# A change to a kernel

A Trainium2 kernel in Tile. Each change is traced through the code before it is run; then its result is given, and at the end why.

## The inputs

From the reference program:

~~~python
kernel_name = 'mk_adj_preln_d1_adj_64_e09971'
def setup_inputs(seed: int = 0):
    np.random.seed(seed)
    _w = jnp.asarray
    def _rec_inputs():
        import jax
        import jax.numpy as jnp
        _gk = jax.random.key(seed)
        x = -0.001547 + 1.001 * jax.random.normal(jax.random.fold_in(_gk, 1), (16, 1024, 64), jnp.float32)
        _a = jax.random.bernoulli(jax.random.fold_in(_gk, 2), 0.00390625, (16, 1024, 1024))
        _a = jnp.logical_or(_a, jnp.swapaxes(_a, -1, -2))
        _a = jnp.logical_or(_a, jnp.eye(1024, dtype=bool))
        _af = _a.astype(jnp.float32)
        adj = _af
        _nm = jnp.ones((16, 1024), dtype=bool)
        nodemask = _nm
        return x, adj, nodemask
    x, adj, nodemask = _rec_inputs()
    def _L0_gnn_setup():
        import jax, jax.numpy as jnp
        import numpy as np
        B, N, C, H = (8, 512, 64, 128)
        T, K = (10, 2)
        TAUS = (0.25, 0.5, 0.75)
        WTS = (0.25, 0.5, 0.25)
        EPS_GIN = 0.0
        AVG_DEG = 32.0
        key = jax.random.key(seed)
        ks = jax.random.split(key, 6)
        x = jax.random.normal(ks[0], (B, N, C), jnp.float32)
        u = jax.random.uniform(ks[1], (B, N, N))
        a = u < AVG_DEG / N
        adj = jnp.maximum(a, jnp.swapaxes(a, 1, 2)).astype(jnp.float32)
        mask = jax.random.bernoulli(ks[2], 0.9, (B, N))
        W1 = jax.random.normal(ks[3], (C, H), jnp.float32) / np.float32(np.sqrt(C))
        b1 = jnp.zeros((H,), jnp.float32)
        W2 = jax.random.normal(ks[4], (H, C), jnp.float32) / np.float32(np.sqrt(H))
        b2 = jnp.zeros((C,), jnp.float32)
        return {'x': x, 'adj': adj, 'mask': mask, 'W1': W1, 'b1': b1, 'W2': W2, 'b2': b2}
    _L0_gnn_all = _L0_gnn_setup()
    _L0_gnn_in = {k: v for k, v in _L0_gnn_all.items() if k in ('W1', 'b1', 'W2', 'b2', )}
    del _L0_gnn_all
    return {
        "x": x,
        "adj": adj,
        "nodemask": nodemask,
        "L0_gnn_W1": _L0_gnn_in["W1"],
        "L0_gnn_b1": _L0_gnn_in["b1"],
        "L0_gnn_W2": _L0_gnn_in["W2"],
        "L0_gnn_b2": _L0_gnn_in["b2"],
    }
~~~

## The kernel

This version passes the check below. Parts that the changes do not touch are left out, as marked.

~~~python
from contextlib import ExitStack
from itertools import chain
import concourse.bass as bass
import concourse.tile as tile
from concourse import mybir
from concourse._compat import with_exitstack
F32 = mybir.dt.float32
F16 = mybir.dt.float16
BF16 = mybir.dt.bfloat16
FP8 = mybir.dt.float8e4
FP8W = mybir.dt.float8e5
I32 = mybir.dt.int32
# ... lines 13 to 15 left out
OP = mybir.AluOpType
AX = mybir.AxisListType
P = 128
N = 1024
C = 64
H = 128
NT = N // P
HALF = 512
# ... lines 24 to 26 left out
NB = 32
NSEL = 6
FIELDS = ((0, 11), (11, 11), (22, 10))
CAP = 24
# ... lines 31 to 47 stand in the diff
    tc: tile.TileContext,
    x: bass.AP,
    adj: bass.AP,
    nodemask: bass.AP,
# ... lines 52 to 55 left out
    cbf: bass.AP,
    cf32: bass.AP,
    ci32: bass.AP,
    out: bass.AP,
):
    nc = tc.nc
    B = x.shape[0]
    assert B % 2 == 0 and x.shape[1:] == (N, C)
    cst = ctx.enter_context(tc.tile_pool(name="cst", bufs=1))
    wk = ctx.enter_context(tc.tile_pool(name="wk", bufs=2))
    psum = ctx.enter_context(tc.tile_pool(name="psum", bufs=1, space=bass.MemoryType.PSUM))
    dram = ctx.enter_context(tc.tile_pool(name="dram", bufs=2, space=bass.MemoryType.DRAM))
    kb = cst.tile([P, BF_AT], BF16, name="kb")
    nc.sync.dma_start(out=kb, in_=cbf[:, :BF_AT])
    kf = cst.tile([P, F32_AT], F32, name="kf")
# ... lines 71 to 73 left out
    (ident16, diff, same, fld0, fld1, fld2, prefix, magic, ones) = (
        kb[:, n * P:(n + 1) * P] for n in range(9)
    )
    fields = (fld0, fld1, fld2)
    iq = kb[:, 9 * P:10 * P]
    ident32 = kf[:, 0:P]
    pick = kf[:, P:P + 124]
    shift = ki[:, 0:1]
    one_i = ki[:, 1:2]
    iota_i = wk.tile([P, N], I32, name="iota_i", tag="skey", bufs=2)
    nc.gpsimd.iota(iota_i, pattern=[[1, N]], base=0, channel_multiplier=0)
    iota = cst.tile([P, N], F16, name="iota")
    nc.vector.tensor_copy(iota, iota_i)
    w1 = cst.tile([C, H], F32, name="w1")
    nc.sync.dma_start(out=w1, in_=W1)
    w2 = cst.tile([H, C], F32, name="w2")
    nc.sync.dma_start(out=w2, in_=W2)
    b1c = cst.tile([H, 1], F32, name="b1c")
    nc.sync.dma_start(out=b1c, in_=b1[:, None])
    b2r = cst.tile([1, C], F32, name="b2r")
    nc.sync.dma_start(out=b2r, in_=b2[None, :])
    ones_r = cst.tile([1, P], F32, name="ones_r")
# ... lines 96 to 108 left out
    def prep_pair(pr):
        xt = wk.tile([P, NT, 2, C], F32, name="xt")
# ... lines 111 to 114 left out
        rows = xt.rearrange("p t b c -> p (t b) c")
# ... lines 116 to 126 left out
        nc.scalar.activation(var, var, AF.Sqrt, bias=eps, scale=1.0 / C)
# ... lines 128 to 134 left out
        for half in range(2):
            tp = psum.tile([P, 4, P], F32, name="tp", tag="pk", bufs=2)
# ... lines 137 to 156 left out
        key, idx = ht, iota
        for s, pairs in exchanges():
# ... lines 159 to 179 left out
        rest = key
# ... lines 181 to 189 left out
        key = wk.tile([P, N], F32, name="kp", tag="skey", bufs=2)
        nc.vector.scalar_tensor_tensor(key, idx, float(N), iota, OP.mult, OP.add)
        yield
        for s, pairs in exchanges():
# ... lines 194 to 204 left out
        for half in range(2):
            tp = psum.tile([P, 4, P], F32, name="tp", tag="pk", bufs=2)
# ... lines 207 to 220 left out
            at = wk.tile([P, N], F32, name="at")
            nc.sync.dma_start(out=at, in_=at_batch(adj, b).rearrange("o n m -> (o n) m")[t * P:(t + 1) * P, :])
            ne = wk.tile([P, N], BF16, name="ne")
# ... lines 224 to 229 left out
            rk = wk.tile([P, N], F16, name="rk")
# ... lines 231 to 238 left out
            first = wk.tile([P, 1], F32, name="first")
# ... lines 240 to 264 left out
        for n, (lo, bits) in enumerate(FIELDS):
# ... lines 266 to 278 left out
    def main(b, background):
# ... lines 280 to 290 left out
        coef = wk.tile([P, 2, NSEL, HALF], BF16, name="coef", bufs=1)
        for half in range(2):
# ... lines 293 to 296 left out
            last = wk.tile([P, HALF], F32, name="last", bufs=1)
# ... lines 298 to 302 left out
                lo = wk.tile([P, HALF], I32, name="lo", tag="qi", bufs=2)
# ... lines 304 to 309 left out
        agg = []
        for half in range(2):
# ... lines 312 to 367 left out
            at = psum.tile([P, HALF], F32, name="place")
# ... lines 369 to 387 left out
        st = {}
# ... lines 389 to 409 left out
        res = wk.tile([P, NT, C], F32, name="res")
        for half in range(2):
            o = wk.tile([C, HALF], F32, name="o", bufs=1)
            nc.scalar.copy(o, agg[half])
            hp = psum.tile([P, HALF], F32, name="hp", tag="pk", bufs=2)
            nc.tensor.matmul(hp, w1, o, start=True, stop=True)
            h1 = wk.tile([P, HALF], F32, name="h1", bufs=1)
            nc.scalar.activation(h1, hp, AF.Relu, bias=b1c)
            yp = psum.tile([P, 4, C], F32, name="yp", tag="pk", bufs=2)
# ... lines 419 to 426 left out
    def drain(gen):
        for _ in gen:
            pass
    with tc.For_i(0, B, 2) as first:
        first_b.append(first)
        drain(prep_pair(0))
        for b in range(2):
            drain(prep_batch(b))
            main(b, iter(()))
@with_exitstack
def list_layer(
# ... lines 438 to 446 left out
    cbf: bass.AP,
    cf32: bass.AP,
    out: bass.AP,
    flag: bass.AP,
):
    nc = tc.nc
    B = x.shape[0]
    assert x.shape[1:] == (N, C)
    cst = ctx.enter_context(tc.tile_pool(name="cst", bufs=1))
# ... lines 456 to 471 stand in the diff
    nc.gpsimd.iota(iota_i, pattern=[[1, N]], base=0, channel_multiplier=0)
    iota = cst.tile([P, N], F16, name="iota")
    nc.vector.tensor_copy(iota, iota_i)
    w1 = cst.tile([P, H], F32, name="w1")
    for n in range(2):
        nc.sync.dma_start(out=w1[n * C:(n + 1) * C], in_=W1)
    w2 = cst.tile([H, C], F32, name="w2")
    nc.sync.dma_start(out=w2, in_=W2)
    b1c = cst.tile([H, 1], F32, name="b1c")
    nc.sync.dma_start(out=b1c, in_=b1[:, None])
    b2r = cst.tile([1, C], F32, name="b2r")
    nc.sync.dma_start(out=b2r, in_=b2[None, :])
    ones_r = cst.tile([1, P], F32, name="ones_r")
    nc.vector.memset(ones_r, 1.0)
    eps = cst.tile([P, 1], F32, name="eps")
    nc.vector.memset(eps, EPS)
    quarter = cst.tile([P, 1], F32, name="quarter")
    nc.vector.memset(quarter, 0.25)
    mask = cst.tile([P, B, NT], F32, name="mask")
# ... lines 491 to 503 stand in the diff
        for t in range(NT):
            at = wk.tile([P, N], F32, name="at", bufs=2)
            nc.sync.dma_start(out=at, in_=adj[b, t * P:(t + 1) * P, :])
# ... lines 507 to 513 stand in the diff
                        tp[:, s], sg[:, m * P:(m + 1) * P], ident16, start=(s == 0), stop=(s == 3 and t // 4 != n),
                        skip_group_check=True,
                    )
                if t // 4 == n:
                    nc.tensor.matmul(tp[:, t % 4], minus16, ident16, start=False, stop=True, skip_group_check=True)
                nc.scalar.activation(
# ... lines 520 to 531 stand in the diff
        nc.vector.tensor_scalar(many, nb, 10.0, None, OP.is_gt)
        nc.vector.tensor_scalar(sk, sk, 1, None, OP.logical_shift_right)
        nc.vector.tensor_tensor(many, many, mask[:, b], OP.mult)
        bias = wk.tile([P, NT], F32, name="bias")
        nc.vector.tensor_scalar(bias, sk, -1.5, -2047.0, OP.mult, OP.add)
        half = wk.tile([P, NT], F32, name="half")
        nc.vector.tensor_scalar(half, sk, 0.5, 1.0, OP.mult, OP.add)
        nc.vector.tensor_tensor(half, half, many, OP.mult)
        nc.vector.tensor_scalar(half, half, 1.0, None, OP.subtract)
        nbs[b] = bias, half
        yield 1.4
# ... lines 543 to 569 stand in the diff
    def keep(b):
        ne, rem = neT.pop(b), rems.pop(b)
        for t in range(NT):
# ... lines 573 to 579 stand in the diff
                    at = (4 * n + s) * P
                    nc.tensor.matmul(kp[:, s], rem[:, t, at:at + P], minus, start=False, stop=(s == 3))
                nc.scalar.activation(kept[:, 4 * n:4 * n + 4], kp, AF.Relu, saturate=False)
            code = psum.tile([P, NT, 33], F32, name="code", tag="code", bufs=2)
            for s in range(NT):
                nc.tensor.matmul(
                    code[:, s], kept[:, s], nibble, start=(s == 0), stop=(s == NT - 1), skip_group_check=True
                )
            nc.scalar.copy(pack[:, t, :KEYS], code.rearrange("p s k -> p (s k)"))
            yield 0.1
    def order(b):
        num = wk.tile([P, NT], F32, name="num")
        nc.vector.tensor_reduce(num, pack[:, :, :KEYS].rearrange("p t (s k) -> p t s k", k=33)[:, :, :, 32], AX.X, OP.add)
        nc.vector.tensor_scalar(over[:, 0, b], num, float(CAP - 1), None, OP.subtract)
        nc.vector.tensor_scalar(num, num, float(CAP - 1), None, OP.min)
        shape = [P, NT, CAP]
# ... lines 596 to 601 left out
        ps = psum.tile([P, NT + 1, CAP], F32, name="ps", tag="misc")
        for t in range(NT):
            nc.tensor.matmul(
                ps, ones16, more[:, t:t + 1].to_broadcast([P, NT + 1, CAP]), start=(t == 0), stop=False
            )
        for t in range(NT - 1):
            nc.tensor.matmul(
                ps[:, t + 1:NT], ones16, same[:, t:t + 1].to_broadcast([P, NT - 1 - t, CAP]),
                start=False, stop=False,
            )
        nc.tensor.matmul(ps[:, :NT], before16, same, start=False, stop=True)
        at = wk.tile(shape, F32, name="at_e", bufs=1)
# ... lines 614 to 620 stand in the diff
        numP = wk.tile([P, NT], F32, name="numP")
# ... lines 622 to 627 stand in the diff
            nc.vector.tensor_scalar(perm[:, t], iota, place_f[:, t:t + 1], None, OP.is_equal)
            yield 0.45
        perms[b] = perm, numP
# ... lines 631 to 644 stand in the diff
            for at in range(lo, hi, 8):
                nc.vector.max(keys[:, at:at + 8], left)
                if at + 8 < hi:
                    nc.vector.match_replace(rest, keys[:, at:at + 8], left, 0.0)
                    left = rest
            yield 0.45 * (hi - lo) / 4 - 0.45
        kI = wk.tile([P, PASSED[-1]], I32, name="kI")
        nc.vector.tensor_copy(kI, keys)
        at = wk.tile([P, PASSED[-1]], I32, name="at_i")
        nc.vector.tensor_scalar(at, kI, 255, None, OP.bitwise_and)
        nc.vector.tensor_scalar(at, at, -4, 1021, OP.mult, OP.add)
        cand = wk.tile([P, 4, PASSED[-1]], F32, name="cand", bufs=1)
        for e in range(4):
            bit = wk.tile([P, PASSED[-1]], I32, name="bit")
            nc.vector.tensor_scalar(bit, kI, 11 - e, 1, OP.logical_shift_right, OP.bitwise_and)
            nc.vector.scalar_tensor_tensor(cand[:, e], at, float(e), bit, OP.add, OP.mult)
        yield 3.0
        for k in range(NT):
            lo, hi = PASSED[k], PASSED[k + 1]
            left = cand[:, :, lo:hi]
            for at in range(lo, hi, 8):
                nc.vector.max(found[:, at:at + 8], left)
# ... lines 667 to 683 stand in the diff
        yield 1.5
    def weights(coef, num, n, top):
        at4 = wk.tile([P, n, 4], F32, name=f"at4_{n}")
        nc.vector.tensor_tensor(
            at4, num[:, :, None].to_broadcast([P, n, 4]), tau4[:, None, :].to_broadcast([P, n, 4]), OP.mult
        )
        hat = wk.tile([P, n, top, 4], F32, name=f"hat_{n}", bufs=1)
        nc.vector.tensor_tensor(
            hat, at4[:, :, None, :].to_broadcast([P, n, top, 4]),
            place[:, None, :top, None].to_broadcast([P, n, top, 4]), OP.subtract,
        )
        nc.scalar.activation(hat, hat, AF.Abs)
        nc.scalar.activation(hat, hat, AF.Relu, bias=quarter, scale=-0.25)
        nc.vector.tensor_reduce(coef, hat, AX.X, OP.add)
# ... lines 698 to 709 stand in the diff
        nc.scalar.activation(sq, h, AF.Square)
        var = wk.tile([P, NT], F32, name="var")
        nc.vector.tensor_reduce(var, sq, AX.X, OP.add)
        nc.scalar.activation(var, var, AF.Sqrt, bias=eps, scale=1.0 / C)
        nc.vector.reciprocal(var, var)
# ... lines 715 to 720 stand in the diff
        tables[b] = dram.tile([1 + N, C], F32, name="htab", bufs=4)
        for tab in (tables[b], group_tab[grp][at]):
# ... lines 723 to 746 stand in the diff
    def let_go(held):
        if held < 0.8:
# ... lines 749 to 864 stand in the diff
            done += cost / total
            while side is not None and spent / side_total < done:
                got = next(side, None)
                if got is None:
                    side = None
                else:
                    spent += got
        for _ in side or ():
            pass
    def both(*gens):
        gens = list(gens)
        while gens:
            for g in list(gens):
                got = next(g, None)
                if got is None:
# ... lines 880 to 887 stand in the diff
    def drain(*gens):
# ... lines 889 to 919 stand in the diff
    nc.tensor.matmul(fp, worst, ones_col(cst, nc), start=True, stop=True)
    nc.vector.tensor_scalar(flag, fp, 0.0, None, OP.is_gt)
def ones_col(pool, nc):
# ... lines 923 to 930 stand in the diff
    while p < size:
        k = p
        while k >= 1:
            for j in range(k % p, size - k, 2 * k):
                for i in range(min(k, size - j - k)):
                    if (i + j) // (2 * p) == (i + j + k) // (2 * p) and i + j + k < n:
                        pairs.append((i + j, i + j + k))
            k //= 2
        p *= 2
    return pairs
# ... lines 941 to 946 left out
def network(n, outs):
    text = SHORT.get(n)
    pairs = [(int(a, 16), int(b, 16)) for a, b in zip(text[::2], text[1::2])] if text else batcher(n)
    live, used = set(outs), []
    for a, b in reversed(pairs):
        if a in live or b in live:
# ... lines 953 to 959 stand in the diff
    tc: tile.TileContext,
    x: bass.AP,
    adj: bass.AP,
# ... lines 963 to 967 left out
    cbf: bass.AP,
    cf32: bass.AP,
    ci32: bass.AP,
    out: bass.AP,
):
# ... lines 973 to 975 left out
    full = tc.nc.values_load(flag[0:1, 0:1], min_val=0, max_val=1)
    with tc.If(full > 0):
        dense_layer(tc, x, adj, nodemask, W1, b1, W2, b2, cbf, cf32, ci32, out)
def constants():
# ... lines 980 to 984 left out
    mats = [
# ... lines 986 to 990 left out
        block * float(1 << 23),
        np.ones((P, P)),
        np.broadcast_to(mm, (P, P)),
    ]
    cbf = np.concatenate([np.asarray(a, np.float32) for a in mats], 1).astype(ml_dtypes.bfloat16)
    pick = np.arange(124)[None, :] - 60 == np.arange(P)[:, None] // NB
    cf32 = np.concatenate([np.eye(P), pick], 1).astype(np.float32)
    pos = np.arange(P) % NB
    inside = sum(np.where((pos >= lo) & (pos < lo + bits), pos - lo, 0) for lo, bits in FIELDS)
    ci32 = np.stack([30 - inside, np.ones(P)], 1).astype(np.int32)
    upper = 1.0 * (k < m) + 2048.0 * (k == m)
    nibble = sum(2.0 ** (11 - e) * (np.arange(P)[:, None] == 4 * np.arange(32)[None, :] + e) for e in range(4))
# ... lines 1003 to 1021 stand in the diff
    import numpy as np
    import concourse.bacc as bacc
    from concourse.bass_utils import run_bass_kernel_spmd
    cbf, cf32, ci32 = constants()
    given = {
        "x": x, "adj": adj, "nodemask": np.asarray(nodemask).view(np.uint8),
        "w1": L0_gnn_W1, "b1": L0_gnn_b1, "w2": L0_gnn_W2, "b2": L0_gnn_b2,
        "cbf": cbf, "cf32": cf32, "ci32": ci32,
# ... lines 1030 to 1032 left out
    for name, a in given.items():
        a = np.ascontiguousarray(a)
        arrays[f"in_{name}_dram"] = a
        args.append(nc.dram_tensor(f"in_{name}_dram", a.shape, mybir.dt.from_np(a.dtype), kind="ExternalInput").ap())
    args.append(nc.dram_tensor("out_dram", tuple(x.shape), F32, kind="ExternalOutput").ap())
# ... lines 1038 to 1041 left out
~~~

## The check

Each version is built for the chip and then run in the instruction-level simulator with its race detector on. The run must end, and the outputs must be finite and agree with the reference within bounds. A version can fail by a data race, a semaphore race, a deadlock, NaN or inf, wrong values, a read of memory that it has not written, or a refusal by the build. The simulator fills memory that was never written with NaN and refuses most reads of bytes that still belong to an earlier tile. Tile gives a tile its slot at its first write; tiles of one tag take their slots in the order in which the code first writes them, while other ready work may be reordered; a deadlock over slots is found when the kernel is built.

## Change 1, to the kernel above

~~~diff
--- before.py
+++ after.py
@@ -31,17 +31,24 @@
 TOP = 19
 CAPS = (13, 11, 11, 10, 9, 8, 7, 6)
 CLASSES = (((0,), 13), ((1, 2, 3), 11), ((4, 5), 9), ((6, 7), 7))
+LEAST = (8, 4, 4, 4, 4, 4, 0, 0)
 MANY = 10
 FEW = 32
 GROUP = 8
 KEYS = NT * 33
 PASSED = (0, 24, 40, 56, 72, 80, 88, 96, 104)
 BIG = 3.0e38
+FIRST = CAPS[0] - 1
+OWN = KEYS
+VALUES = OWN + 3
+PACKED = VALUES + 3 * C
 BF_AT = 10 * P
-BF_COLS = 11 * P + 33
+FP8_PARTS = (0, P, 2 * P, 3 * P, 4 * P, 4 * P + 33, 4 * P + 48)
+BF_PARTS = (0, P, 2 * P, 3 * P, 4 * P, 4 * P + PACKED, 4 * P + PACKED + NT, 4 * P + PACKED + 3 * NT)
 F32_AT = P + 124
-F32_PARTS = (0, P, P + 4, P + 4 + TOP, P + 28 + TOP, P + 36 + TOP, P + 44 + TOP, P + 44 + TOP + GROUP // 4)
-F32_COLS = F32_PARTS[-1]
+F32_PARTS = [0]
+for width in (P, 4, TOP, CAP, NT, NT, NT, GROUP // 4, GROUP // 4):
+    F32_PARTS.append(F32_PARTS[-1] + width)
 @with_exitstack
 def dense_layer(
     ctx: ExitStack,
@@ -456,16 +463,19 @@
     wk = ctx.enter_context(tc.tile_pool(name="wk", bufs=2))
     psum = ctx.enter_context(tc.tile_pool(name="psum", bufs=1, space=bass.MemoryType.PSUM))
     dram = ctx.enter_context(tc.tile_pool(name="dram", bufs=2, space=bass.MemoryType.DRAM))
-    kb = cst.tile([P, BF_COLS], BF16, name="kb")
-    nc.sync.dma_start(out=kb, in_=cbf[:, BF_AT:BF_AT + BF_COLS])
-    ident16, ones16, base = kb[:, 0:P], kb[:, P:2 * P], kb[0:1, 2 * P:2 * P + KEYS + 1]
-    minus16, before16 = kb[:, 5 * P:6 * P], kb[:, 6 * P:7 * P]
-    kw = cst.tile([P, 4 * P + 33], FP8W, name="kw")
-    nc.vector.tensor_copy(kw, kb[:, 7 * P:11 * P + 33], saturate=False)
-    plus, minus, upper, full, nibble = (*(kw[:, n * P:(n + 1) * P] for n in range(4)), kw[:, 4 * P:])
-    kf = cst.tile([P, F32_COLS], F32, name="kf")
-    nc.sync.dma_start(out=kf, in_=cf32[:, F32_AT:F32_AT + F32_COLS])
-    ident32, tau4, place, desc, cap, row, shift = (
+    raw = wk.tile([P, FP8_PARTS[-1]], BF16, name="raw", tag="sg")
+    nc.sync.dma_start(out=raw, in_=cbf[:, BF_AT:BF_AT + FP8_PARTS[-1]])
+    kw = cst.tile([P, FP8_PARTS[-1]], FP8W, name="kw")
+    nc.vector.tensor_copy(kw, raw, saturate=False)
+    plus, minus, upper, full, nibble, one = (kw[:, lo:hi] for lo, hi in zip(FP8_PARTS, FP8_PARTS[1:]))
+    kb = cst.tile([P, BF_PARTS[-1]], BF16, name="kb")
+    nc.sync.dma_start(out=kb, in_=cbf[:, BF_AT + FP8_PARTS[-1]:])
+    ident16, ones16, minus16, before16, base, blocks, own2 = (
+        kb[:, lo:hi] for lo, hi in zip(BF_PARTS, BF_PARTS[1:])
+    )
+    kf = cst.tile([P, F32_PARTS[-1]], F32, name="kf")
+    nc.sync.dma_start(out=kf, in_=cf32[:, F32_AT:F32_AT + F32_PARTS[-1]])
+    ident32, tau4, place, desc, cap, least, row, shift, out_row = (
         kf[:, lo:hi] for lo, hi in zip(F32_PARTS, F32_PARTS[1:])
     )
     iota_i = wk.tile([P, N], I32, name="iota_i", tag="at", bufs=2)
@@ -491,13 +501,14 @@
     mu = wk.tile([P, B, NT], U8, name="mu", bufs=1)
     nc.sync.dma_start(out=mu, in_=nodemask.rearrange("b (t p) -> p b t", p=P))
     nc.vector.tensor_copy(mask, mu)
-    over = cst.tile([P, 2, B, NT], F32, name="over")
-    place_of = cst.tile([P, B, NT], I32, name="place_of")
+    over = cst.tile([P, 3, B, NT], F32, name="over")
+    mask2 = cst.tile([P, B, NT], F32, name="mask2")
+    node = cst.tile([P, B, NT], F32, name="node")
     neT, nbs, rems, perms = {}, {}, {}, {}
-    pack = cst.tile([P, NT, KEYS + 1], F16, name="pack")
-    nc.vector.tensor_scalar(pack[:, :, KEYS], row, 1.0, None, OP.add)
-    lists, coefs, tables, ys = {}, {}, {}, {}
-    group_idx, group_num, group_tab = {}, {}, {}
+    pack = cst.tile([P, NT, PACKED], BF16, name="pack")
+    nc.vector.tensor_copy(pack[:, :, OWN:OWN + 2], own2.rearrange("p (t k) -> p t k", k=2))
+    lists, owns, coefs, tables = {}, {}, {}, {}
+    group_idx, group_own, group_num, group_mask, group_tab, counts = {}, {}, {}, {}, {}, {}
     def load(b):
         ne = wk.tile([P, NT, N], FP8, name="ne", bufs=2)
         neT[b] = ne
@@ -507,7 +518,7 @@
             sg = wk.tile([P, N], BF16, name="sg")
             nc.scalar.activation(sg, at, AF.Sign)
             for n in range(2):
-                tp = psum.tile([P, 4, P], F32, name="tp", tag="mx", bufs=4)
+                tp = psum.tile([P, 4, P], F32, name="tp", tag="mx", bufs=3)
                 for s in range(4):
                     m = 4 * n + s
                     nc.tensor.matmul(
@@ -520,12 +531,17 @@
                     ne[:, 4 * n:4 * n + 4, t * P:(t + 1) * P], tp, AF.Relu, saturate=False
                 )
             yield 0.1
+        cnt = wk.tile([NT, N], BF16, name="cnt", bufs=1)
+        counts[b] = cnt
+        for n in range(2):
+            cols = slice(n * HALF, (n + 1) * HALF)
+            cp = psum.tile([NT, HALF], F32, name="cp", tag="mx", bufs=3)
+            for s in range(NT):
+                nc.tensor.matmul(cp, one[:, 7 - s:15 - s], ne[:, s, cols], start=(s == 0), stop=(s == NT - 1))
+            nc.scalar.copy(cnt[:, cols], cp)
         nb = psum.tile([P, NT], F32, name="nb", tag="misc")
         for t in range(NT):
-            for s in range(NT):
-                nc.tensor.matmul(
-                    nb[:, t:t + 1], ne[:, s, t * P:(t + 1) * P], full[:, 0:1], start=(s == 0), stop=(s == NT - 1)
-                )
+            nc.tensor.matmul(nb[:, t:t + 1], cnt[:, t * P:(t + 1) * P], ones16[0:NT, 0:1], start=True, stop=True)
         sk = wk.tile([P, NT], I32, name="sk")
         nc.vector.tensor_scalar(sk, nb, 1.0, None, OP.add)
         many = wk.tile([P, NT], F32, name="many")
@@ -543,27 +559,23 @@
     def drop(b):
         ne = neT[b]
         bias, half = nbs.pop(b)
+        cnt = counts.pop(b)
         rem = wk.tile([P, NT, N], BF16, name="rem", tag="wide", bufs=1)
         rems[b] = rem
         for t in range(NT):
             ts = slice(t * P, (t + 1) * P)
             dist = wk.tile([P, N], F16, name="dist")
             for n in range(2):
-                rk = psum.tile([P, HALF], F32, name="rk", tag="mx", bufs=4)
-                last = 4 * n + 3
-                for s in range(last + 1):
-                    lo = max(s - 4 * n, 0)
-                    if s >= 4 * n:
-                        nc.tensor.matmul(
-                            rk[:, lo * P:(lo + 1) * P], ne[:, s, ts], upper,
-                            start=(s == 0), stop=(s == last), skip_group_check=True,
-                        )
-                        lo += 1
-                    if lo < 4:
-                        nc.tensor.matmul(
-                            rk[:, lo * P:], ne[:, s, ts], full[:, None, :].to_broadcast([P, 4 - lo, P]),
-                            start=(s == 0 and n == 1), stop=False, skip_group_check=True,
-                        )
+                rk = psum.tile([P, HALF], F32, name="rk", tag="mx", bufs=3)
+                nc.tensor.matmul(
+                    rk, cnt[:, ts], blocks[0:NT, 4 * n:4 * n + 4, None].to_broadcast([NT, 4, P]), start=True, stop=False,
+                    skip_group_check=True,
+                )
+                for s in range(4):
+                    nc.tensor.matmul(
+                        rk[:, s * P:(s + 1) * P], ne[:, 4 * n + s, ts], upper, start=False, stop=(s == 3),
+                        skip_group_check=True,
+                    )
                 nc.scalar.activation(dist[:, n * HALF:(n + 1) * HALF], rk, AF.Abs, bias=bias[:, t:t + 1])
             nc.vector.tensor_scalar(rem[:, t], dist, half[:, t:t + 1], None, OP.is_equal)
             yield 0.5
@@ -573,7 +585,7 @@
             ts = slice(t * P, (t + 1) * P)
             kept = wk.tile([P, NT, P], FP8, name="kept")
             for n in range(2):
-                kp = psum.tile([P, 4, P], F32, name="kp", tag="mx", bufs=4)
+                kp = psum.tile([P, 4, P], F32, name="kp", tag="mx", bufs=3)
                 nc.tensor.matmul(kp, plus, ne[:, 4 * n:4 * n + 4, ts], start=True, stop=False)
                 nc.tensor.matmul(kp, minus, rem[:, 4 * n:4 * n + 4, ts], start=False, stop=False)
                 for s in range(4):
@@ -614,7 +626,7 @@
         nc.vector.tensor_tensor(at, ps[:, :NT], same, OP.mult)
         place_f = wk.tile([P, NT], F32, name="place_f")
         nc.vector.tensor_reduce(place_f, at, AX.X, OP.add)
-        nc.vector.tensor_scalar(place_of[:, b], place_f, float(N - 1), 0.0, OP.min, OP.max)
+        nc.vector.scalar_tensor_tensor(mask2[:, b], place_f, float(FEW), mask[:, b], OP.is_ge, OP.mult)
         nc.vector.tensor_tensor(
             at, ps[:, NT:].to_broadcast(shape), row[:, :, None].to_broadcast(shape), OP.is_le
         )
@@ -622,6 +634,7 @@
         nc.vector.tensor_reduce(numP, at[:, :, 1:], AX.X, OP.add)
         nc.vector.tensor_scalar(numP, numP, -1.0, float(CAP - 1), OP.mult, OP.add)
         nc.vector.tensor_tensor(over[:, 1, b], numP, cap, OP.subtract)
+        nc.vector.tensor_tensor(over[:, 2, b], least, numP, OP.subtract)
         yield 2.2
         perm = wk.tile([P, NT, N], BF16, name="perm", tag="wide", bufs=1)
         for t in range(NT):
@@ -631,14 +644,15 @@
     def collect(b):
         perm, numP = perms.pop(b)
         keys = wk.tile([P, PASSED[-1]], F32, name="keys")
-        found = wk.tile([P, PASSED[-1] + NT], F32, name="found")
+        found = wk.tile([P, PASSED[-1] + 1], F32, name="found")
+        st = wk.tile([P, NT, PACKED - OWN], BF16, name="st", bufs=1)
         for k in range(NT):
-            flat = psum.tile([P, KEYS + 1], F32, name="codeP", tag="code", bufs=2)
+            flat = psum.tile([P, PACKED], F32, name="codeP", tag="code", bufs=2)
             code = flat[:, :KEYS].rearrange("p (s k) -> p s k", k=33)
-            nc.tensor.matmul(flat, ones16[0:1], base, start=True, stop=False)
+            nc.tensor.matmul(flat, ones16[0:1], base[0:1], start=True, stop=False)
             for t in range(NT):
                 nc.tensor.matmul(flat, perm[:, t, k * P:(k + 1) * P], pack[:, t], start=False, stop=(t == NT - 1))
-            nc.scalar.copy(found[:, PASSED[-1] + k:PASSED[-1] + k + 1], flat[:, KEYS:])
+            nc.scalar.copy(st[:, k], flat[:, OWN:])
             left = code[:, :, :32]
             rest = wk.tile([P, NT, 32], F32, name="rest", bufs=1)
             lo, hi = PASSED[k], PASSED[k + 1]
@@ -667,17 +681,29 @@
                 if at + 8 < hi:
                     nc.vector.match_replace(left, found[:, at:at + 8], left, 0.0)
             yield 0.25 * (hi - lo) / 4 - 0.25
-        idx = wk.tile([P, PASSED[-1] + NT], I32, name="idx", bufs=4)
+        idx = wk.tile([P, PASSED[-1] + 1], I32, name="idx", bufs=4)
+        nc.vector.tensor_tensor(node[:, b], st[:, :, 0], st[:, :, 1], OP.add)
+        nc.vector.tensor_copy(found[:, PASSED[-1]:], node[:, b, 0:1])
         nc.vector.tensor_scalar(idx, found, float(N), 0.0, OP.min, OP.max)
+        nc.vector.tensor_scalar(node[:, b], node[:, b], 1.0, None, OP.subtract)
         lists[b] = idx
+        if b % 2 == 0:
+            owns[b // 2] = wk.tile([P, NT, 2, C], F32, name="own", bufs=3)
+        own = owns[b // 2][:, :, b % 2]
+        hi, mid, lo = (st[:, :, VALUES - OWN + C * n:VALUES - OWN + C * n + C] for n in range(3))
+        nc.vector.tensor_tensor(own, hi, mid, OP.add)
+        nc.vector.tensor_tensor(own, own, lo, OP.add)
         grp, at = divmod(b, GROUP)
         if at == 0:
-            group_idx[grp] = wk.tile([P, GROUP // 4, CAP], I32, name="gidx", bufs=1)
-            group_num[grp] = wk.tile([P, GROUP // 4], F32, name="gnum", bufs=1)
-        rows = slice(FEW * (at % 4), FEW * (at % 4) + FEW)
-        nc.sync.dma_start(out=group_idx[grp][rows, at // 4, :CAP - 1], in_=idx[0:FEW, 0:CAP - 1])
-        nc.sync.dma_start(out=group_idx[grp][rows, at // 4, CAP - 1:], in_=idx[0:FEW, PASSED[-1]:PASSED[-1] + 1])
-        nc.sync.dma_start(out=group_num[grp][rows, at // 4:at // 4 + 1], in_=numP[0:FEW, 0:1])
+            group_idx[grp] = wk.tile([P, GROUP // 4, CAP - 1 - FIRST], I32, name="gidx", bufs=2)
+            group_own[grp] = wk.tile([P, GROUP // 4], I32, name="gown", bufs=2)
+            group_num[grp] = wk.tile([P, GROUP // 4], F32, name="gnum", bufs=2)
+            group_mask[grp] = wk.tile([P, GROUP // 4], BF16, name="gmask", bufs=2)
+        rows, q = slice(FEW * (at % 4), FEW * (at % 4) + FEW), slice(at // 4, at // 4 + 1)
+        nc.sync.dma_start(out=group_idx[grp][rows, at // 4], in_=idx[0:FEW, FIRST:CAP - 1])
+        nc.sync.dma_start(out=group_own[grp][rows, q], in_=idx[0:FEW, PASSED[-1]:])
+        nc.sync.dma_start(out=group_num[grp][rows, q], in_=numP[0:FEW, 0:1])
+        nc.sync.dma_start(out=group_mask[grp][rows, q], in_=st[0:FEW, 0, 2:3])
         if b % 2 == 0:
             coefs[b // 2] = wk.tile([P, 2, NT, MANY], F32, name="coef", bufs=3)
         weights(coefs[b // 2][:, b % 2], numP, NT, MANY)
@@ -698,12 +724,12 @@
     none = cst.tile([1, C], F32, name="none")
     nc.vector.memset(none, BIG)
     def normalize(b):
-        xt = wk.tile([P, NT, C], F32, name="xt", tag="xr", bufs=2)
+        xt = wk.tile([P, NT, C], F32, name="xt", bufs=1)
         nc.sync.dma_start(out=xt, in_=x[b].rearrange("(t p) c -> p t c", p=P))
         mean = wk.tile([P, NT], F32, name="mean")
         nc.vector.tensor_reduce(mean, xt, AX.X, OP.add)
         nc.vector.tensor_scalar(mean, mean, 1.0 / C, None, OP.mult)
-        h = wk.tile([P, NT, C], F32, name="h", bufs=2)
+        h = wk.tile([P, NT, C], F32, name="h", bufs=1)
         nc.vector.tensor_tensor(h, xt, mean[:, :, None].to_broadcast([P, NT, C]), OP.subtract)
         yield 1.6
         sq = wk.tile([P, NT, C], F32, name="sq", tag="res", bufs=1)
@@ -715,6 +741,9 @@
         yield 0.9
         nc.vector.tensor_tensor(h, h, var[:, :, None].to_broadcast([P, NT, C]), OP.mult)
         nc.vector.tensor_scalar(h, h, 0.0, None, OP.max)
+        hi, mid, lo = (pack[:, :, VALUES + C * n:VALUES + C * n + C] for n in range(3))
+        nc.scalar.copy(hi, h)
+        nc.scalar.copy(pack[:, :, OWN + 2], mask[:, b])
         grp, at = divmod(b, GROUP)
         if at == 0:
             group_tab[grp] = dram.tile([GROUP, 1 + N, C], F32, name="gtab", bufs=2)
@@ -723,24 +752,26 @@
             nc.sync.dma_start(out=tab[0:1], in_=none)
             nc.sync.dma_start(out=tab[1:].rearrange("(t p) c -> p t c", p=P), in_=h)
         yield 1.2
-    gathered = {}
-    def y_rows(b):
-        if b not in ys:
-            ys[b] = dram.tile([N, C], F32, name="yd", bufs=B)
-        return ys[b]
-    def fetch(m, halves=(0, 1)):
-        for tiles, slots in CLASSES:
+        rest = wk.tile([P, NT, C], F32, name="hrest", tag="res", bufs=1)
+        nc.vector.tensor_tensor(rest, h, hi, OP.subtract)
+        nc.scalar.copy(mid, rest)
+        nc.vector.tensor_tensor(lo, rest, mid, OP.subtract)
+        yield 1.5
+    pairs = B // 2
+    gathered, groups = {}, {}
+    def fetch(m, classes=CLASSES, halves=(0, 1)):
+        for tiles, slots in classes:
             n = len(tiles)
             if (m, tiles) not in gathered:
-                gathered[m, tiles] = wk.tile([P, slots + 1, 2, n, C], F32, name=f"g{tiles[0]}")
+                gathered[m, tiles] = wk.tile([P, slots, n, 2, C], F32, name=f"g{tiles[0]}", bufs=2 - tiles[0] // 4)
             g = gathered[m, tiles]
-            for k in tiles:
-                for h in halves:
-                    idx, tab = lists[2 * m + h], tables[2 * m + h]
-                    for s in (*range(CAPS[k] - 1), slots - 1):
-                        at = PASSED[-1] + k if s == slots - 1 else PASSED[k] + s
+            for h in halves:
+                idx, tab = lists[2 * m + h], tables[2 * m + h]
+                for k in tiles:
+                    for s in range(CAPS[k] - 1):
+                        at = PASSED[k] + s
                         nc.gpsimd.indirect_dma_start(
-                            out=g[:, s, h, k - tiles[0]], out_offset=None, in_=tab,
+                            out=g[:, s, k - tiles[0], h], out_offset=None, in_=tab,
                             in_offset=bass.IndirectOffsetOnAxis(ap=idx[:, at:at + 1], axis=0),
                         )
     pause = cst.tile([P, 1], F32, name="pause")
@@ -749,116 +780,169 @@
             return held
         nc.vector.memset(pause, 0.0)
         return 0.0
-    def sort(g, slots, top, coef, acc):
-        nc.tensor.matmul(acc, ident32, g[:, slots - 1], start=True, stop=False)
-        shape = [P] + list(g.shape[2:])
-        where, spare = list(range(slots)), slots
-        cost = 0.15 + shape[-1] * shape[-2] * (shape[-3] if len(shape) > 3 else 1) / 960
-        held = 0.0
-        for lo, hi, low, high in NETWORKS[slots]:
-            pa, pb = where[lo], where[hi]
+    def sort(lines, spare, first, top, coef, acc):
+        lines, slots = list(lines), len(lines)
+        shape = list(spare.shape)
+        size = 1
+        for d in shape[1:]:
+            size *= d
+        cost, held = 0.15 + size / 960, 0.0
+        for lo, hi, low, high in NETWORKS[slots, first, top]:
+            pa, pb = lines[lo], lines[hi]
             if low and high:
-                nc.vector.tensor_tensor(g[:, spare], g[:, pa], g[:, pb], OP.min)
-                nc.vector.tensor_tensor(g[:, pb], g[:, pa], g[:, pb], OP.max)
-                where[lo], spare = spare, pa
+                nc.vector.tensor_tensor(spare, pa, pb, OP.min)
+                nc.vector.tensor_tensor(pb, pa, pb, OP.max)
+                lines[lo], spare = spare, pa
                 yield 2 * cost
             else:
-                to = pa if low else pb
-                nc.vector.tensor_tensor(g[:, to], g[:, pa], g[:, pb], OP.min if low else OP.max)
+                nc.vector.tensor_tensor(pa if low else pb, pa, pb, OP.min if low else OP.max)
                 yield cost
             held = let_go(held + cost * (low + high))
-        for s in range(top):
-            v = g[:, where[s]]
+        for s in range(first, top):
+            v = lines[s]
             nc.vector.tensor_tensor(v, v, coef(s).to_broadcast(shape), OP.mult)
-            nc.tensor.matmul(acc, ident32, v, start=False, stop=(s == top - 1))
+            nc.tensor.matmul(acc, ident32, v, start=False, stop=(s == top - 1), skip_group_check=True)
             held = let_go(held + cost)
             yield cost
+    def terms(acc, out):
+        for n in range(3):
+            to = out[n]
+            nc.scalar.copy(to, acc)
+            if n < 2:
+                nc.tensor.matmul(acc, minus16, to, start=False, stop=True, skip_group_check=True)
     def aggregate(m):
         coef = coefs.pop(m)
-        o = wk.tile([P, 2, NT, C], F32, name="o", bufs=1)
-        for tiles, slots in CLASSES:
-            lo, n = tiles[0], len(tiles)
-            g = gathered.pop((m, tiles))
-            for k in tiles:
-                if CAPS[k] < slots:
-                    nc.vector.memset(g[:, CAPS[k] - 1:slots - 1, :, k - lo], BIG)
-            acc = psum.tile([P, 2, n, C], F32, name="acc", tag="agg")
-            yield from sort(g, slots, wanted(slots), lambda s: coef[:, :, lo:lo + n, s:s + 1], acc)
-            nc.scalar.copy(o[:, :, lo:lo + n], acc)
+        own = owns.pop(m)
+        grp, at = divmod(2 * m, GROUP)
+        if at == 0:
+            groups[grp] = wk.tile([P, CAP + 1, GROUP // 4, C], F32, name="gg", bufs=1)
+        gg, g0 = groups[grp], gathered[m, CLASSES[0][0]]
         for h in range(2):
-            b = 2 * m + h
-            y = wk.tile([P, NT, C], F32, name="y", bufs=1)
-            yield from mlp(o[:, h], NT, y)
-            yd = y_rows(b)
-            nc.sync.dma_start(out=yd[FEW:P], in_=y[FEW:P, 0])
-            nc.sync.dma_start(out=yd[P:].rearrange("(t p) c -> p t c", p=P), in_=y[:, 1:])
-    def mlp(o, n, y):
-        half = n // 2
-        tp = psum.tile([P, half, P], F32, name="ot", tag="misc")
-        for m in range(half):
-            nc.tensor.transpose(tp[:, m], o[:, 2 * m:2 * m + 2].rearrange("p t c -> p (t c)"), ident32)
-        ot = wk.tile([P, half, P], F32, name=f"ot{n}", bufs=1)
-        nc.scalar.copy(ot, tp)
-        yield 0.0
-        hs = []
-        for p in range(2):
-            hp = psum.tile([P, half, P], F32, name="hp", tag="misc")
-            nc.tensor.matmul(hp, w1[p * C:(p + 1) * C], ot[p * C:(p + 1) * C], start=True, stop=True)
-            h1 = wk.tile([P, half, P], F32, name=f"h1{n}")
+            rows, q = slice(FEW * ((at + h) % 4), FEW * ((at + h) % 4) + FEW), (at + h) // 4
+            nc.sync.dma_start(out=gg[rows, :FIRST, q], in_=g0[0:FEW, :FIRST, 0, h])
+            nc.sync.dma_start(out=gg[rows, CAP - 1, q], in_=own[0:FEW, 0, h])
+        if at + 2 == GROUP:
+            fetch_group(grp)
+        o = wk.tile([P, NT, 2, 3 * C], BF16, name="o", bufs=1)
+        for half in (1, 0):
+            acc = psum.tile([P, 4, 2, C], F32, name="acc", tag="agg", bufs=2)
+            nc.tensor.matmul(
+                acc, ident32, own[:, 4 * half:4 * half + 4], start=True, stop=False, skip_group_check=True
+            )
+            for tiles, slots in CLASSES[2 * half:2 * half + 2][::-1]:
+                lo, n = tiles[0], len(tiles)
+                g = gathered.pop((m, tiles))
+                for k in tiles:
+                    if CAPS[k] < slots:
+                        nc.vector.memset(g[:, CAPS[k] - 1:slots - 1, k - lo], BIG)
+                lines = [*(g[:, s] for s in range(slots - 1)), own[:, lo:lo + n]]
+                yield from sort(
+                    lines, g[:, slots - 1], *window(tiles, slots),
+                    lambda s: coef[:, :, lo:lo + n, s:s + 1].rearrange("p h n s -> p n h s"),
+                    acc[:, lo - 4 * half:lo - 4 * half + n],
+                )
+            if half and m + 1 < pairs:
+                fetch(m + 1, CLASSES[2:])
+            terms(acc, [o[:, 4 * half:4 * half + 4, :, C * n:C * n + C] for n in range(3)])
+        for h in range(2):
+            yield from mlp(2 * m + h, o[:, :, h])
+    def mlp(b, o):
+        res = wk.tile([P, NT, C], F32, name="y")
+        nc.sync.dma_start(out=res, in_=x[b].rearrange("(t p) c -> p t c", p=P))
+        for n in range(2):
+            at = wk.tile([P, NT, HALF], BF16, name="at_p", bufs=1)
+            for t in range(NT):
+                nc.vector.tensor_scalar(
+                    at[:, t], iota[:, n * HALF:(n + 1) * HALF], node[:, b, t:t + 1], None, OP.is_equal
+                )
+                if t % 2:
+                    yield 0.6
+            high = psum.tile([P, HALF], F32, name="high", tag="agg", bufs=2)
+            for t in range(NT):
+                nc.tensor.matmul(high, o[:, t, 0:2 * C], at[:, t], start=(t == 0), stop=(t == NT - 1))
+            low = psum.tile([C, HALF], F32, name="low", tag="agg", bufs=2)
+            for t in range(NT):
+                nc.tensor.matmul(low, o[:, t, 2 * C:], at[:, t], start=(t == 0), stop=(t == NT - 1))
+            highs = wk.tile([P, HALF], F32, name="highs", bufs=1)
+            nc.scalar.copy(highs, high)
+            lows = wk.tile([C, HALF], F32, name="lows", bufs=1)
+            nc.scalar.copy(lows, low)
+            yield 1.0
+            hp = psum.tile([P, HALF], F32, name="hp", tag="misc")
+            nc.tensor.matmul(hp, w1, highs, start=True, stop=False)
+            nc.tensor.matmul(hp, w1[0:C], lows, start=False, stop=True)
+            h1 = wk.tile([P, HALF], F32, name="h1", bufs=1)
             nc.scalar.activation(h1, hp, AF.Relu, bias=b1c)
-            hs.append(h1)
-            yield 0.0
+            yield 1.0
+            rows = slice(4 * n, 4 * n + 4)
+            output(h1, 4, mask2[:, b, rows], res[:, rows])
+            yield 1.0
+        nc.sync.dma_start(out=out[b].rearrange("(t p) c -> p t c", p=P), in_=res)
+    def output(h1, n, mask, x):
         yp = psum.tile([P, n, C], F32, name="yp", tag="misc")
-        nc.tensor.matmul(yp, ones_r, b2r[:, None, :].to_broadcast([1, n, C]), start=True, stop=False)
-        for p in range(2):
-            for m in range(half):
-                nc.tensor.matmul(yp[:, 2 * m + p], hs[p][:, m], w2, start=False, stop=(p == 1 and m == half - 1))
-        nc.scalar.copy(y, yp)
-        yield 0.0
+        nc.tensor.matmul(
+            yp, ones_r, b2r[:, None, :].to_broadcast([1, n, C]), start=True, stop=False, skip_group_check=True
+        )
+        for k in range(n):
+            nc.tensor.matmul(
+                yp[:, k], h1[:, k * P:(k + 1) * P], w2, start=False, stop=(k == n - 1), skip_group_check=True
+            )
+        nc.vector.tensor_tensor(yp, yp, mask[:, :, None].to_broadcast([P, n, C]), OP.mult)
+        nc.vector.tensor_tensor(x, x, yp, OP.add)
+    flat_x, flat_out = x.rearrange("b n c -> (b n) c"), out.rearrange("b n c -> (b n) c")
     def fetch_group(grp):
         n = GROUP // 4
         raw, tab = group_idx.pop(grp), group_tab.pop(grp).rearrange("b n c -> (b n) c")
-        off = wk.tile([P, n, CAP], I32, name="goff", bufs=1)
-        nc.vector.tensor_tensor(off, raw, shift[:, :, None].to_broadcast([P, n, CAP]), OP.add)
-        idx = wk.tile([P, n, CAP], I32, name="gat", bufs=1)
+        off = wk.tile(list(raw.shape), I32, name="goff", bufs=1)
+        nc.vector.tensor_tensor(off, raw, shift[:, :, None].to_broadcast(list(raw.shape)), OP.add)
+        idx = wk.tile(list(raw.shape), I32, name="gat", bufs=1)
         nc.vector.tensor_scalar(idx, off, float(GROUP * (1 + N) - 1), 0.0, OP.min, OP.max)
-        g = wk.tile([P, CAP + 1, n, C], F32, name="gg", bufs=1)
-        gathered["group", grp] = g
+        to = wk.tile([P, n], I32, name="gto", bufs=1)
+        nc.vector.tensor_tensor(to, group_own.pop(grp), out_row, OP.add)
+        nc.vector.tensor_scalar(to, to, float(GROUP * N * grp), None, OP.add)
+        xg = wk.tile([P, n, C], F32, name="gx", bufs=1)
         for k in range(n):
-            for s in range(CAP):
+            for s in range(CAP - 1 - FIRST):
                 nc.gpsimd.indirect_dma_start(
-                    out=g[:, s, k], out_offset=None, in_=tab,
+                    out=groups[grp][:, FIRST + s, k], out_offset=None, in_=tab,
                     in_offset=bass.IndirectOffsetOnAxis(ap=idx[:, k, s:s + 1], axis=0),
                 )
+            nc.gpsimd.indirect_dma_start(
+                out=xg[:, k], out_offset=None, in_=flat_x,
+                in_offset=bass.IndirectOffsetOnAxis(ap=to[:, k:k + 1], axis=0),
+            )
+        gathered["group", grp] = to, xg
     def aggregate_group(grp):
         n = GROUP // 4
-        g = gathered.pop(("group", grp))
+        gg = groups.pop(grp)
+        to, xg = gathered.pop(("group", grp))
         coef = wk.tile([P, n, TOP], F32, name="gcoef", bufs=1)
         weights(coef, group_num.pop(grp), n, TOP)
         yield 1.0
-        acc = psum.tile([P, n, C], F32, name="gacc", tag="agg")
-        yield from sort(g, CAP, TOP, lambda s: coef[:, :, s:s + 1], acc)
-        o = wk.tile([P, n, C], F32, name="go", bufs=1)
-        nc.scalar.copy(o, acc)
-        y = wk.tile([P, n, C], F32, name="gy", bufs=1)
-        yield from mlp(o, n, y)
-        for b in range(GROUP):
-            nc.sync.dma_start(out=y_rows(GROUP * grp + b)[0:FEW], in_=y[FEW * (b % 4):FEW * (b % 4 + 1), b // 4])
-    def finish(b):
-        yn = wk.tile([P, NT, C], F32, name="yn", bufs=2)
-        for t in range(NT):
+        acc = psum.tile([P, n, C], F32, name="gacc", tag="agg", bufs=2)
+        nc.tensor.matmul(acc, ident32, gg[:, CAP - 1], start=True, stop=False, skip_group_check=True)
+        lines = [gg[:, s] for s in range(CAP)]
+        yield from sort(lines, gg[:, CAP], *window((0,), CAP), lambda s: coef[:, :, s:s + 1], acc)
+        o = wk.tile([P, n * C], F32, name="go", bufs=1)
+        nc.scalar.copy(o, acc.rearrange("p k c -> p (k c)"))
+        yield 0.0
+        tp = psum.tile([P, P], F32, name="ot", tag="misc")
+        nc.tensor.transpose(tp, o, ident32)
+        ot = wk.tile([P, P], F32, name="got", bufs=1)
+        nc.scalar.copy(ot, tp)
+        yield 0.0
+        h1 = wk.tile([P, n, P], F32, name="gh1", bufs=1)
+        for k in range(n):
+            hp = psum.tile([P, P], F32, name="hp", tag="misc")
+            nc.tensor.matmul(hp, w1[k * C:(k + 1) * C], ot[k * C:(k + 1) * C], start=True, stop=True)
+            nc.scalar.activation(h1[:, k], hp, AF.Relu, bias=b1c)
+            yield 0.0
+        output(h1.rearrange("p k r -> p (k r)"), n, group_mask.pop(grp), xg)
+        for k in range(n):
             nc.gpsimd.indirect_dma_start(
-                out=yn[:, t], out_offset=None, in_=ys[b],
-                in_offset=bass.IndirectOffsetOnAxis(ap=place_of[:, b, t:t + 1], axis=0),
+                out=flat_out, out_offset=bass.IndirectOffsetOnAxis(ap=to[:, k:k + 1], axis=0),
+                in_=xg[:, k], in_offset=None,
             )
-        yield 0.0
-        xr = wk.tile([P, NT, C], F32, name="xr", bufs=2)
-        nc.sync.dma_start(out=xr, in_=x[b].rearrange("(t p) c -> p t c", p=P))
-        res = wk.tile([P, NT, C], F32, name="res", bufs=1)
-        nc.vector.tensor_tensor(res, yn, mask[:, b, :, None].to_broadcast([P, NT, C]), OP.mult)
-        nc.vector.tensor_tensor(res, res, xr, OP.add)
-        nc.sync.dma_start(out=out[b].rearrange("(t p) c -> p t c", p=P), in_=res)
-        yield 1.4
     def weave(main, total, side, side_total):
         done = spent = 0.0
         for cost in main:
@@ -880,8 +964,9 @@
                     gens.remove(g)
                 else:
                     yield got
-    def prepare(b):
-        yield from both(drop(b), load(b + 1) if b + 1 < B else iter(()), normalize(b))
+    def prepare(b, ahead=True):
+        following = load(b + 1) if ahead and b + 1 < B else iter(())
+        yield from both(drop(b), following, normalize(b))
         yield from keep(b)
         yield from order(b)
         yield from collect(b)
@@ -889,31 +974,18 @@
         for g in gens:
             for _ in g:
                 pass
-    drain(load(0), prepare(0))
-    fetch(0, (0,))
-    drain(prepare(1))
-    pairs, per = B // 2, GROUP // 2
-    ready, waiting = [], []
+    drain(load(0), prepare(0, False))
+    fetch(0, halves=(0,))
+    drain(load(1), prepare(1))
+    fetch(0, halves=(1,))
     for m in range(pairs + 1):
-        begun = [finish(b) for b in ready[:2]]
-        ready = ready[2:]
-        for g in begun:
-            next(g)
-        work = []
-        if m < pairs:
-            if m % per == per - 1:
-                fetch_group(m // per)
-                work.append(aggregate_group(m // per))
-            fetch(m, (0, 1) if m else (1,))
-        if m:
-            work.append(aggregate(m - 1))
-            waiting += [2 * m - 2, 2 * m - 1]
+        if 0 < m < pairs:
+            fetch(m, CLASSES[:2])
+        work = [aggregate(m - 1)] if m else []
+        if m and 2 * m % GROUP == 0:
+            work.append(aggregate_group(2 * m // GROUP - 1))
         side = chain(*(prepare(b) for b in (2 * m + 2, 2 * m + 3) if b < B))
-        weave(chain(*work, *begun, (1.0,)), 115.0 if m else 1.0, side, 85.0)
-        grouped = GROUP * ((m + 1) // per)
-        ready += [b for b in waiting if b < grouped]
-        waiting = [b for b in waiting if b >= grouped]
-    drain(*(finish(b) for b in ready))
+        weave(chain(*work, (1.0,)), 140.0 if m else 1.0, side, 85.0)
     worst = wk.tile([P, 1], F32, name="worst")
     nc.vector.tensor_reduce(worst, over.rearrange("p a b t -> p (a b t)"), AX.X, OP.max)
     fp = psum.tile([1, 1], F32, name="fp", tag="misc")
@@ -923,8 +995,8 @@
     t = pool.tile([P, 1], F32, name="ones_c")
     nc.vector.memset(t, 1.0)
     return t
-def wanted(n):
-    return -(-3 * (n - 1) // 4) + 1
+def window(tiles, n):
+    return min(LEAST[k] for k in tiles) // 4, -(-3 * (n - 1) // 4) + 1
 def batcher(n):
     size = 1 << (n - 1).bit_length()
     pairs, p = [], 1
@@ -953,7 +1025,9 @@
             used.append((a, b, a in live, b in live))
             live |= {a, b}
     return used[::-1]
-NETWORKS = {n: network(n, range(wanted(n))) for n in (CAP, *(slots for _, slots in CLASSES))}
+NETWORKS = {
+    (n, *window(tiles, n)): network(n, range(*window(tiles, n))) for tiles, n in (*CLASSES, ((0,), CAP))
+}
 @with_exitstack
 def quantile_graph_layer(
     ctx: ExitStack,
@@ -1003,19 +1077,23 @@
     nibble = np.concatenate([nibble, np.ones((P, 1))], 1)
     base = 255 - np.arange(2 * P).reshape(NT, 32)
     base = np.concatenate([base, np.zeros((NT, 1))], 1).reshape(1, -1)
-    base = np.concatenate([base, np.zeros((1, 3 * P - KEYS))], 1)
+    base = np.concatenate([base, np.zeros((1, PACKED - KEYS))], 1)
     eye, ones = np.eye(P), np.ones((P, P))
-    lists = np.concatenate(
-        [eye, ones, np.broadcast_to(base, (P, 3 * P)), -eye, 1.0 * (k < m), eye, -eye, upper, ones, nibble], 1
-    )
-    cbf = np.concatenate([cbf, lists.astype(ml_dtypes.bfloat16)], 1)
     p, t = np.arange(P)[:, None], np.arange(NT)[None, :]
+    one = np.broadcast_to(np.arange(15) == 7, (P, 15))
+    blocks = 1.0 * (p < t)
+    own = np.stack([np.broadcast_to(p + 1, (P, NT)), np.broadcast_to(P * t, (P, NT))], 2).reshape(P, 2 * NT)
+    fp8 = [eye, -eye, upper, ones, nibble, one]
+    bf = [eye, ones, -eye, 1.0 * (k < m), np.broadcast_to(base, (P, PACKED)), blocks, own]
+    cbf = np.concatenate([cbf, *(a.astype(ml_dtypes.bfloat16) for a in fp8 + bf)], 1)
     cap = np.where((p < FEW) & (t == 0), CAP, np.asarray(CAPS)[None, :]) - 1
     tau4 = np.broadcast_to([0.25, 0.5, 0.5, 0.75], (P, 4))
     place = np.broadcast_to(np.arange(TOP), (P, TOP))
     desc = np.broadcast_to(CAP - 1 - np.arange(CAP), (P, CAP))
     shift = (4 * np.arange(GROUP // 4)[None, :] + p // FEW) * (1 + N)
-    parts = [np.eye(P), tau4, place, desc, cap, P * t + p, shift]
+    out_row = (4 * np.arange(GROUP // 4)[None, :] + p // FEW) * N - 1
+    least = np.broadcast_to(LEAST, (P, NT))
+    parts = [np.eye(P), tau4, place, desc, cap, least, P * t + p, shift, out_row]
     cf32 = np.concatenate([cf32, *parts], 1).astype(np.float32)
     return cbf, cf32, ci32
 def kernel(x, adj, nodemask, L0_gnn_W1, L0_gnn_b1, L0_gnn_W2, L0_gnn_b2):
~~~

### Trace

1. The diff in order.
 - Constants: LEAST, FIRST=12, OWN=264, VALUES=267, PACKED=459, and the part tables.
 - Setup: `raw` (tag sg), `kw`, `kb`, `kf`; `over` grows to 3 planes; `mask2` and `node` are new; `pack` becomes BF16 [P,8,459].
 - load: `cnt` (bufs=1), `cp` (tag mx, now 3 banks), and `nb` from `cnt`.
 - drop: `rk` from `cnt` and `blocks`. order: `mask2`, `over[:,2]`.
 - collect: `st`, `node`, `own` (bufs=3), group tiles. normalize: hi/mid/lo into `pack`.
 - fetch: `g` loses its own slot, bufs 2 or 1. sort takes lines and a window; `terms`, `mlp`, `output` and the group path are rewritten; `out` is scattered.
 - finish and the `yd` tables go; main loop and constants follow.

2. Constant layout. FP8 columns: 4·128+33+15 = 560 = `FP8_PARTS[-1]`. BF16: 4·128+459+8+16 = 995 = `BF_PARTS[-1]`, so `cbf[:, BF_AT + FP8_PARTS[-1]:]` fits `kb`. `base` is 264+195=459 wide. The F32 order eye, tau4, place, desc, cap, least, row, shift, out_row matches the unpacking. Closed.

3. PSUM banks: mx 3, code 2, misc 1, agg 2 make 8. `codeP` is 459·4 = 1836 B, `acc` is 4·2·64·4 = 2048 B, `high` 2048 B. Each fits one bank.

4. Counts. `one[:, 7 - s:15 - s]` has its 1 at column 7, so local column s is 1: s=0 takes 7:15, s=7 takes 0:8. Row s of `cp` is the count in block s. Counts are at most 128, exact in bf16. `nb` sums the eight rows with `ones16[0:NT, 0:1]`.
 `blocks` is p<t, so for n=1, s=0 the prefix uses blocks 0..3. The first matmul covers all 512 columns with start=True; the `upper` matmuls then add on set bits. This equals the removed triangular loop.

5. Does load(b+1) overwrite the single `cnt` while drop(b) reads it? In `both`, round 1 runs drop t=0 and load t=0, round 8 runs t=7 of each. In round 9 drop ends, then load writes `cnt`. The reader is always earlier in code, so the slot release precedes the write. prepare(0, False) skips the load and load(1) is drained before prepare(1). No slot cycle.

6. Pack in bf16. Key codes are four bits times 256, exact; the count column is at most 128; own parts p+1 and 128t are exact. Columns 264:266 come from `own2`, 266 from mask, 267:459 from hi, mid, lo; all are written in normalize(b) or setup before collect(b). `pack` has one copy, but prepares run serially, and the next normalize follows collect. Three bf16 parts carry an fp32 value. `node` is copied into `found[:, 104:]` before 1 is subtracted, so `idx[:,104]` is id+1.

7. Fetch and sort. `g0` has 13 slots: 12 gathered, slot 12 spare. Own is the last line, so the line count is `slots`. Class (1,2,3): tile 3 has 9 gathered, the memset fills slot 9, slot 10 is spare. Class (6,7): tile 7 gathers 5, slot 5 BIG, slot 6 spare. Spare is written before any read, since it is a min output.
 Windows: (13,2,10), (11,1,9), (9,1,7), (7,0,6), (24,2,19), all keys of NETWORKS. Are the dropped low coefficients zero? `0.25*num` is at least 1 for num 4 and 2 for num 8, so the hats below vanish; `over[:, 2]` flags lesser counts. With a mean degree near 8, the ranked tiles meet LEAST.
 Coefficient APs are [P,n,2,C] with a zero last step, three free dims.

8. Does sort destroy own too early? `matmul(acc, ident32, own[...])` and the copies `gg[rows, CAP - 1, q]` are coded before the sort, and are tracked readers. The `g0` copies also precede its sort.

9. Slots over time. g4 and g6 have one copy: `fetch(m + 1, CLASSES[2:])` stands after both half-1 sorts. g0/g1 have two: m and m+1. `own` and `coef` live for m-1, m, m+1: three. `idx` has 4: loop 2 replaces those of batches 2,3, whose last gathers were coded in loop 1. Group tiles: group 1 begins in loop 3, group 0 is popped in loop 4; two copies suffice. `gg` has one: aggregate_group(0) in loop 4, groups[1] in loop 5. No cycle.

10. `terms`: copy to bf16, then `minus16` subtracts it with start=False on set bits, twice. All columns were written by the start=True matmul, so bits are set; the Trainium skill's PSUM page says a matmul without first_mm adds there. Result parts hi, mid, lo are finite, as BIG only meets zero coefficients.

11. `mlp`: o[:, t, 0:128] against at[place, node] gives hi and mid rows on 128 partitions; `w1` holds W1 twice, which sums them, and `w1[0:C]` adds lows. Tiles 4n+k match `h1[:, k*P]`. `mask2` zeroes places below 32, so `res` holds x there. `output` writes fp32 PSUM from VectorE with one PSUM input: legal. Misc tiles are filled and read between yields.

12. Group path. `gg` slots 0..11 come from g0, 12..22 are gathered, 23 own, 24 spare; eight images fill 4·32 rows times q=0,1. `to` = id+1+(4k+p//32)·1024-1+8192·grp, unique and at most 16383. The SBUF rows align with `gmask`, `gnum`.

13. Can the scatter to `flat_out` meet the earlier `out[b]` DMA? The DMA skill page says queues do not order them; a semaphore must. aggregate(3) writes out[7] in code before aggregate_group(0), both name the `out` tensor, and Tile derives a wait from the access history. It rests on views of a kernel argument being tracked as one tensor.

14. SBUF. g shrinks from 88064 to 63488 B; yn, one xt, one h, ot8 and h1 copies go, about 15 KB more. Added: own 12288, at_p 8192, highs and lows 4096, st 3120, pack 3104, cnt 2048, o 2048, y 2048, h1 2048 and small ones. Growth is close to zero; the full total cannot be formed.

15. No fault was found. The riskiest access is the scatter over `out` after the dense row writes, closed by code order and the tracked tensor; the cnt slot is closed by the round count. The forecast is a pass, with residual risk in the `out` ordering and in space.

Verdict before the run: it passes the check (chance of passing: 77 in 100).

### Result

The version passed the check. It also gave the right result on a Trainium2 chip.

## Why change 1 passed

A near version deadlocked:

~~~text
DeadlockException: Deadlock detected!
Tile gmask_10223 (needed by I-10227, InstDMACopy from kernel.py::706) is waiting for a slot of tag 'gmask' (without tag= or offset=, a tile's tag is its name) of pool 'wk' (bufs=1); all of that tag's slots are held by gmask_869.
Tile gg_14630 (needed by I-14632, InstDMACopy from kernel.py::824) is waiting for a slot of tag 'gg' (without tag= or offset=, a tile's tag is its name) of pool 'wk' (bufs=1); all of that tag's slots are held by gg_4015.
[cut]
~~~

From that version to this one:

~~~diff
--- before.py
+++ after.py
@@ -696,8 +696,8 @@
         grp, at = divmod(b, GROUP)
         if at == 0:
-            group_idx[grp] = wk.tile([P, GROUP // 4, CAP - 1 - FIRST], I32, name="gidx", bufs=1)
-            group_own[grp] = wk.tile([P, GROUP // 4], I32, name="gown", bufs=1)
-            group_num[grp] = wk.tile([P, GROUP // 4], F32, name="gnum", bufs=1)
-            group_mask[grp] = wk.tile([P, GROUP // 4], BF16, name="gmask", bufs=1)
+            group_idx[grp] = wk.tile([P, GROUP // 4, CAP - 1 - FIRST], I32, name="gidx", bufs=2)
+            group_own[grp] = wk.tile([P, GROUP // 4], I32, name="gown", bufs=2)
+            group_num[grp] = wk.tile([P, GROUP // 4], F32, name="gnum", bufs=2)
+            group_mask[grp] = wk.tile([P, GROUP // 4], BF16, name="gmask", bufs=2)
         rows, q = slice(FEW * (at % 4), FEW * (at % 4) + FEW), slice(at // 4, at // 4 + 1)
         nc.sync.dma_start(out=group_idx[grp][rows, at // 4], in_=idx[0:FEW, FIRST:CAP - 1])
@@ -782,5 +782,4 @@
         return 0.0
     def sort(lines, spare, first, top, coef, acc):
-        nc.tensor.matmul(acc, ident32, lines[-1], start=True, stop=False, skip_group_check=True)
         lines, slots = list(lines), len(lines)
         shape = list(spare.shape)
@@ -828,4 +827,7 @@
         for half in (1, 0):
             acc = psum.tile([P, 4, 2, C], F32, name="acc", tag="agg", bufs=2)
+            nc.tensor.matmul(
+                acc, ident32, own[:, 4 * half:4 * half + 4], start=True, stop=False, skip_group_check=True
+            )
             for tiles, slots in CLASSES[2 * half:2 * half + 2][::-1]:
                 lo, n = tiles[0], len(tiles)
@@ -919,4 +921,5 @@
         yield 1.0
         acc = psum.tile([P, n, C], F32, name="gacc", tag="agg", bufs=2)
+        nc.tensor.matmul(acc, ident32, gg[:, CAP - 1], start=True, stop=False, skip_group_check=True)
         lines = [gg[:, s] for s in range(CAP)]
         yield from sort(lines, gg[:, CAP], *window((0,), CAP), lambda s: coef[:, :, s:s + 1], acc)
~~~

The place most easily broken is the lifetime of the group tiles. `collect(8)` creates group 1's `gidx`, `gown`, `gnum` and `gmask` in loop 3, as `side` work. Group 0's are popped one loop later: `gidx` and `gown` in `fetch_group`, called from `aggregate(3)`, and `gnum` and `gmask` in `aggregate_group(0)`. With `bufs=2` both groups are held.

The near version had `bufs=1`. The message names this pair: `gmask_10223` waits for the slot held by `gmask_869`, whose last reader, in `output`, is coded later. `gg_14630` waiting on `gg_4015` is likely a consequence, since `aggregate_group(0)` ends the use of the old `gg` before `aggregate(4)` needs the new one. The rule, that a new tile is written only once an old slot is free, comes from the check and the message.

The other hunks guard a different risk, not run. In the near version `sort` issued `start=True` once per class into the shared `acc` bank. By the Trainium skill's PSUM page, each start clears the written bits of the whole bank in the quadrants it writes. The first class's columns would then be overwritten, not reduced, by `minus16` in `terms`. One start over all four tiles of the half, before either sort, keeps every bit set.

The trace in hindsight. Step 9 decided it: group 1 begins in loop 3, group 0 is popped in loop 4, and two copies suffice. Step 10 closed the bank-clear risk with the single `start=True` over all columns. Recounted: 8 banks, 560 and 995 constant columns, 88064 against 63488 B for the gathered tiles, 13 slots in the first class, row index at most 16383. Step 13 rested on how views of `out` are tracked, and step 14 left the space total unformed; the build and the race-checked run settle both for this version. Step 7's "mean degree near 8" was an estimate from the inputs. The pass does not prove that the ranked tiles meet `LEAST`, since a raised flag would make `dense_layer` compute the output instead.

To carry over. When per-group tiles are filled by work prepared ahead, find the loop that first writes the next group's tile and the loop that last reads the old one, and compare with `bufs`. When several sorts share one accumulator bank that is later added to, check that only one start clears it.
